# Starting semaphore credits for the head-output stores of the causal attention stage and for every progress semaphore of the six-layer local-attention/FFN stage

A Trainium2 kernel in raw Bass, reviewed for correctness before it was run.

## The reference

~~~python
import numpy as np
import jax
import jax.numpy as jnp
def _softmax(x, axis=-1):
    return jax.nn.softmax(x, axis=axis)
def _gelu(x):
    return jax.nn.gelu(x, approximate=True)
def _silu(x):
    return jax.nn.silu(x)
def _sigmoid(x):
    return jax.nn.sigmoid(x)
def _layernorm(x, axis=-1, eps=1e-05):
    m = jnp.mean(x, axis=axis, keepdims=True)
    v = jnp.var(x, axis=axis, keepdims=True)
    return (x - m) / jnp.sqrt(v + eps)
def _scatter_add(tgt, idx, src, axis=0):
    return tgt.at[idx].add(src)
def _segment_sum(src, seg, n):
    return jax.ops.segment_sum(src, seg, n)
kernel_name = 'mk_sandwich_d1_jaxref_r8_d8c8e3'
def setup_inputs(seed: int=0):
    np.random.seed(seed)
    _w = jnp.asarray
    def _L0_attn_setup():
        import jax, jax.numpy as jnp
        import numpy as np
        N_EMBD = 128
        N_HEAD = 16
        DK = N_EMBD // N_HEAD
        key = jax.random.key(seed)
        k1, k2, k3 = jax.random.split(key, 3)
        x = jax.random.normal(k1, (2, 256, N_EMBD), dtype=jnp.float32)
        w_attn = jax.random.normal(k2, (3 * N_EMBD, N_EMBD), dtype=jnp.float32) * N_EMBD ** (-0.5)
        w_proj = jax.random.normal(k3, (N_EMBD, N_EMBD), dtype=jnp.float32) * N_EMBD ** (-0.5)
        return {'x': x, 'w_attn': w_attn, 'w_proj': w_proj}
    _L0_attn_in = _L0_attn_setup()
    def _L0_ffn_setup():
        import jax, jax.numpy as jnp
        import numpy as np
        DIM = 128
        DEPTH = 6
        HEADS = 16
        DIM_HEAD = 64
        WINDOW = 32
        INNER = HEADS * DIM_HEAD
        DIM_INNER = int(DIM * 4 * 2 / 3)
        QK_SCALE = 8.0
        def shift_tokens(t):
            a, s = jnp.split(t, 2, -1)
            s = jnp.pad(s, ((0, 0), (1, 0), (0, 0)))[:, :-1]
            return jnp.concatenate([a, s], -1)
        def l2norm(t):
            return t / jnp.maximum(jnp.linalg.norm(t, axis=-1, keepdims=True), 1e-12)
        def rotate_half(x):
            x1, x2 = jnp.split(x, 2, -1)
            return jnp.concatenate([-x2, x1], -1)
        def rotary_tables(n):
            half = jnp.arange(0, DIM_HEAD, 2, dtype=jnp.float32)
            inv_freq = 1.0 / 10000.0 ** (half / DIM_HEAD)
            t = jnp.arange(n, dtype=jnp.float32)
            freqs = t[:, None] * inv_freq[None, :]
            freqs = jnp.concatenate([freqs, freqs], -1)
            base_scale = (half + 0.4 * DIM_HEAD) / (1.4 * DIM_HEAD)
            power = (t - n // 2) / (WINDOW // 2)
            scale = base_scale[None, :] ** power[:, None]
            scale = jnp.concatenate([scale, scale], -1)
            return (freqs, scale)
        def local_attention(q, k, v):
            b, h, n, d = q.shape
            w = WINDOW
            nw = n // w
            bq = q.reshape(b, h, nw, w, d)
            bk = k.reshape(b, h, nw, w, d)
            bv = v.reshape(b, h, nw, w, d)
            def look(t):
                p = jnp.pad(t, ((0, 0), (0, 0), (1, 0), (0, 0), (0, 0)))
                return jnp.concatenate([p[:, :, :nw], p[:, :, 1:]], axis=3)
            bk2, bv2 = (look(bk), look(bv))
            seq = jnp.arange(n).reshape(nw, w)
            seq_p = jnp.pad(seq, ((1, 0), (0, 0)), constant_values=-1)
            jt = jnp.concatenate([seq_p[:nw], seq_p[1:]], axis=1)
            it = seq[:, :, None]
            jb = jt[:, None, :]
            mask = (it < jb) | (it > jb + w) | (jb == -1)
            sim = jnp.einsum('bhwie,bhwje->bhwij', bq, bk2) * QK_SCALE
            sim = jnp.where(mask, -jnp.finfo(sim.dtype).max, sim)
            attn = jax.nn.softmax(sim, -1)
            out = jnp.einsum('bhwij,bhwje->bhwie', attn, bv2)
            return out.reshape(b, h, n, d)
        def attn_layer(x, Wqkv, qs, ksc, Wo):
            b, n, _ = x.shape
            qkv = x @ Wqkv
            q, k, v = jnp.split(qkv, 3, -1)
            sh = lambda t: t.reshape(b, n, HEADS, DIM_HEAD).transpose(0, 2, 1, 3)
            q, k, v = (sh(q), sh(k), sh(v))
            q = l2norm(q) * qs
            k = l2norm(k) * ksc
            freqs, scale = rotary_tables(n)
            cos, sin = (jnp.cos(freqs), jnp.sin(freqs))
            q = q * cos * scale + rotate_half(q) * sin * scale
            inv = 1.0 / scale
            k = k * cos * inv + rotate_half(k) * sin * inv
            out = local_attention(q, k, v)
            out = out.transpose(0, 2, 1, 3).reshape(b, n, INNER)
            return out @ Wo
        def ffn_layer(x, g, bln, W1, b1, W2, b2):
            mu = x.mean(-1, keepdims=True)
            var = ((x - mu) ** 2).mean(-1, keepdims=True)
            xn = (x - mu) / jnp.sqrt(var + 1e-05) * g + bln
            hg = xn @ W1 + b1
            a, gate = jnp.split(hg, 2, -1)
            return a * jax.nn.gelu(gate, approximate=False) @ W2 + b2
        key = jax.random.key(seed)
        ks = jax.random.split(key, 8)
        B, N = (2, 256)
        init = lambda k, shape: jax.random.normal(k, shape, jnp.float32) * 0.02
        return {'x': jax.random.normal(ks[0], (B, N, DIM), jnp.float32), 'Wqkv': init(ks[1], (DEPTH, DIM, 3 * INNER)), 'q_scale': jnp.ones((DEPTH, DIM_HEAD), jnp.float32), 'k_scale': jnp.ones((DEPTH, DIM_HEAD), jnp.float32), 'Wo': init(ks[2], (DEPTH, INNER, DIM)), 'ln_g': jnp.ones((DEPTH, DIM), jnp.float32), 'ln_b': jnp.zeros((DEPTH, DIM), jnp.float32), 'W1': init(ks[3], (DEPTH, DIM, 2 * DIM_INNER)), 'b1': jnp.zeros((DEPTH, 2 * DIM_INNER), jnp.float32), 'W2': init(ks[4], (DEPTH, DIM_INNER, DIM)), 'b2': jnp.zeros((DEPTH, DIM), jnp.float32)}
    _L0_ffn_in = _L0_ffn_setup()
    _d = {'L0_attn_x': _L0_attn_in['x'], 'L0_attn_w_attn': _L0_attn_in['w_attn'], 'L0_attn_w_proj': _L0_attn_in['w_proj'], 'L0_ffn_Wqkv': _L0_ffn_in['Wqkv'], 'L0_ffn_q_scale': _L0_ffn_in['q_scale'], 'L0_ffn_k_scale': _L0_ffn_in['k_scale'], 'L0_ffn_Wo': _L0_ffn_in['Wo'], 'L0_ffn_ln_g': _L0_ffn_in['ln_g'], 'L0_ffn_ln_b': _L0_ffn_in['ln_b'], 'L0_ffn_W1': _L0_ffn_in['W1'], 'L0_ffn_b1': _L0_ffn_in['b1'], 'L0_ffn_W2': _L0_ffn_in['W2'], 'L0_ffn_b2': _L0_ffn_in['b2']}
    _x0 = _d['L0_attn_x']
    _d['L0_attn_x'] = jax.random.normal(jax.random.fold_in(jax.random.key(seed), 1), (1, 2048, 128), dtype=_x0.dtype)
    del _x0
    return _d
def reference(L0_attn_x, L0_attn_w_attn, L0_attn_w_proj, L0_ffn_Wqkv, L0_ffn_q_scale, L0_ffn_k_scale, L0_ffn_Wo, L0_ffn_ln_g, L0_ffn_ln_b, L0_ffn_W1, L0_ffn_b1, L0_ffn_W2, L0_ffn_b2):
    def _L0_attn_ref(x, w_attn, w_proj):
        import jax, jax.numpy as jnp
        import numpy as np
        N_EMBD = 128
        N_HEAD = 16
        DK = N_EMBD // N_HEAD
        b, t, c = x.shape
        qkv = jnp.einsum('btc,oc->bto', x, w_attn)
        q, k, v = jnp.split(qkv, 3, axis=-1)
        q = q.reshape(b, t, N_HEAD, DK).transpose(0, 2, 1, 3)
        k = k.reshape(b, t, N_HEAD, DK).transpose(0, 2, 1, 3)
        v = v.reshape(b, t, N_HEAD, DK).transpose(0, 2, 1, 3)
        attn = jnp.einsum('bhqd,bhkd->bhqk', q, k) * DK ** (-0.5)
        mask = jnp.triu(jnp.ones((t, t), dtype=bool), k=1)
        attn = jnp.where(mask, -jnp.inf, attn)
        attn = jax.nn.softmax(attn, axis=-1)
        out = jnp.einsum('bhqk,bhkd->bhqd', attn, v)
        out = out.transpose(0, 2, 1, 3).reshape(b, t, c)
        out = jnp.einsum('btc,oc->bto', out, w_proj)
        return out
    def _L0_ffn_ref(x, Wqkv, q_scale, k_scale, Wo, ln_g, ln_b, W1, b1, W2, b2):
        import jax, jax.numpy as jnp
        import numpy as np
        DIM = 128
        DEPTH = 6
        HEADS = 16
        DIM_HEAD = 64
        WINDOW = 32
        INNER = HEADS * DIM_HEAD
        DIM_INNER = int(DIM * 4 * 2 / 3)
        QK_SCALE = 8.0
        def shift_tokens(t):
            a, s = jnp.split(t, 2, -1)
            s = jnp.pad(s, ((0, 0), (1, 0), (0, 0)))[:, :-1]
            return jnp.concatenate([a, s], -1)
        def l2norm(t):
            return t / jnp.maximum(jnp.linalg.norm(t, axis=-1, keepdims=True), 1e-12)
        def rotate_half(x):
            x1, x2 = jnp.split(x, 2, -1)
            return jnp.concatenate([-x2, x1], -1)
        def rotary_tables(n):
            half = jnp.arange(0, DIM_HEAD, 2, dtype=jnp.float32)
            inv_freq = 1.0 / 10000.0 ** (half / DIM_HEAD)
            t = jnp.arange(n, dtype=jnp.float32)
            freqs = t[:, None] * inv_freq[None, :]
            freqs = jnp.concatenate([freqs, freqs], -1)
            base_scale = (half + 0.4 * DIM_HEAD) / (1.4 * DIM_HEAD)
            power = (t - n // 2) / (WINDOW // 2)
            scale = base_scale[None, :] ** power[:, None]
            scale = jnp.concatenate([scale, scale], -1)
            return (freqs, scale)
        def local_attention(q, k, v):
            b, h, n, d = q.shape
            w = WINDOW
            nw = n // w
            bq = q.reshape(b, h, nw, w, d)
            bk = k.reshape(b, h, nw, w, d)
            bv = v.reshape(b, h, nw, w, d)
            def look(t):
                p = jnp.pad(t, ((0, 0), (0, 0), (1, 0), (0, 0), (0, 0)))
                return jnp.concatenate([p[:, :, :nw], p[:, :, 1:]], axis=3)
            bk2, bv2 = (look(bk), look(bv))
            seq = jnp.arange(n).reshape(nw, w)
            seq_p = jnp.pad(seq, ((1, 0), (0, 0)), constant_values=-1)
            jt = jnp.concatenate([seq_p[:nw], seq_p[1:]], axis=1)
            it = seq[:, :, None]
            jb = jt[:, None, :]
            mask = (it < jb) | (it > jb + w) | (jb == -1)
            sim = jnp.einsum('bhwie,bhwje->bhwij', bq, bk2) * QK_SCALE
            sim = jnp.where(mask, -jnp.finfo(sim.dtype).max, sim)
            attn = jax.nn.softmax(sim, -1)
            out = jnp.einsum('bhwij,bhwje->bhwie', attn, bv2)
            return out.reshape(b, h, n, d)
        def attn_layer(x, Wqkv, qs, ksc, Wo):
            b, n, _ = x.shape
            qkv = x @ Wqkv
            q, k, v = jnp.split(qkv, 3, -1)
            sh = lambda t: t.reshape(b, n, HEADS, DIM_HEAD).transpose(0, 2, 1, 3)
            q, k, v = (sh(q), sh(k), sh(v))
            q = l2norm(q) * qs
            k = l2norm(k) * ksc
            freqs, scale = rotary_tables(n)
            cos, sin = (jnp.cos(freqs), jnp.sin(freqs))
            q = q * cos * scale + rotate_half(q) * sin * scale
            inv = 1.0 / scale
            k = k * cos * inv + rotate_half(k) * sin * inv
            out = local_attention(q, k, v)
            out = out.transpose(0, 2, 1, 3).reshape(b, n, INNER)
            return out @ Wo
        def ffn_layer(x, g, bln, W1, b1, W2, b2):
            mu = x.mean(-1, keepdims=True)
            var = ((x - mu) ** 2).mean(-1, keepdims=True)
            xn = (x - mu) / jnp.sqrt(var + 1e-05) * g + bln
            hg = xn @ W1 + b1
            a, gate = jnp.split(hg, 2, -1)
            return a * jax.nn.gelu(gate, approximate=False) @ W2 + b2
        for i in range(DEPTH):
            x = attn_layer(shift_tokens(x), Wqkv[i], q_scale[i], k_scale[i], Wo[i]) + x
            x = ffn_layer(shift_tokens(x), ln_g[i], ln_b[i], W1[i], b1[i], W2[i], b2[i]) + x
        return x
    x = L0_attn_x
    x = x + _layernorm(_L0_attn_ref(_layernorm(x, axis=-1), L0_attn_w_attn, L0_attn_w_proj), axis=-1)
    x = x + _layernorm(_L0_ffn_ref(_layernorm(x, axis=-1), L0_ffn_Wqkv, L0_ffn_q_scale, L0_ffn_k_scale, L0_ffn_Wo, L0_ffn_ln_g, L0_ffn_ln_b, L0_ffn_W1, L0_ffn_b1, L0_ffn_W2, L0_ffn_b2), axis=-1)
    return x
_drawn_inputs = setup_inputs
def setup_inputs(seed=0):
    import zlib
    import numpy as np
    out = dict(_drawn_inputs(seed))
    spreads = {'L0_ffn_q_scale': (1.0, 0.6),
     'L0_ffn_k_scale': (1.0, 0.6),
     'L0_ffn_ln_g': (1.0, 0.6),
     'L0_ffn_ln_b': (0.0, 0.8),
     'L0_ffn_b1': (0.0, 0.8),
     'L0_ffn_b2': (0.0, 0.348)}
    factors = {'L0_ffn_W1': 4.519, 'L0_ffn_W2': 4.42}
    for name, (base, spread) in spreads.items():
        noise = np.random.default_rng([zlib.crc32(name.encode()), seed]).standard_normal(out[name].shape)
        drawn = base * np.exp(spread * noise) if base else spread * noise
        out[name] = jnp.asarray(drawn.astype(out[name].dtype))
    for name, factor in factors.items():
        out[name] = (out[name] * factor).astype(out[name].dtype)
    return out
~~~

## The kernel before

This version passed the check below.

Parts that the change does not touch are left out, as marked.

~~~python
from contextlib import ExitStack
import concourse.bass as bass
from concourse import mybir
F32 = mybir.dt.float32
BF16 = mybir.dt.bfloat16
ALU = mybir.AluOpType
ACT = mybir.ActivationFunctionType
AX = mybir.AxisListType
P = 128
WINDOW = 32
DIM_HEAD = 64
QK_SCALE = 8.0
LN_EPS = 1e-5
NORM_EPS = 1e-12
MASKED = -1e30
LOWEST = -3e38
BANK = 512
PARTS = 3
HEADS1 = 16
def sandwich_kernel(nc, x_in, w_attn, w_proj, wqkv, q_scale, k_scale, wo, ln_g, ln_b, w1, b1, w2, b2,
                    rot_tables, halo_factor, window_mask, out):
    T, C = x_in.shape[1], x_in.shape[2]
    NT = T // P
    NCH = T // BANK
    DK = C // HEADS1
    DEPTH = wqkv.shape[0]
    INNER = wqkv.shape[2] // 3
    HEADS = INNER // DIM_HEAD
    PAIRS = HEADS // 2
    FF = w2.shape[1]
    NF = 3
    FW = [(FF + NF - 1) // NF] * (NF - 1)
    FW.append(FF - sum(FW))
    FO = [sum(FW[:j]) for j in range(NF)]
    NW = P // WINDOW
# ... lines 36 to 50 left out
    with outer:
        def alloc(ctx):
            def sb(name, shape, dt=F32):
                return ctx.enter_context(nc.sbuf_tensor(name, shape, dt))
            def ps(name, shape, dt=F32):
                return ctx.enter_context(nc.psum_tensor(name, shape, dt))
            def sem(name):
                made = ctx.enter_context(nc.semaphore(name))
# ... lines 59 to 62 left out
        q_parts = nc.dram_tensor("q_parts", [PARTS, P, T], BF16, kind="Internal").ap()
        k_parts = nc.dram_tensor("k_parts", [PARTS, P, T], BF16, kind="Internal").ap()
        o_heads = nc.dram_tensor("o_heads", [HEADS1, DK + 1, T], F32, kind="Internal").ap()
# ... lines 66 to 75 left out
        Y = sb("Y", [P, T + 1])
# ... lines 77 to 103 left out
        with ExitStack() as ctx:
# ... lines 105 to 121 left out
            NQK = 2 * NCH
            NTURN = (NT + 4) // 4
            with nc.Block() as block:
# ... lines 125 to 188 left out
                def _(pe):
                    pe.wait_ge(const_made, 9)
                    pe.wait_ge(w_loaded, 32)
                    for n in range(NTURN):
# ... lines 193 to 196 left out
                        for j in range(4):
                            src = w_rows[:, j, :] if n == 0 else yrow[:, 4 * (n - 1) + j, :]
                            last = pe.transpose(turned[n % 2][:, j * P:(j + 1) * P], src, ident[:])
                        last.then_inc(turn_full, 1)
                    for u in range(NQK):
                        pe.wait_ge(turn_free, u // 2 + 2)
                        if u >= 2:
                            pe.wait_ge(r1_made, u - 1)
                        pe.matmul(proj[u % 2][:], w_t[:, u % 2, :], xn_t[:, u // 2 * BANK:(u // 2 + 1) * BANK],
                                  start=True, stop=True).then_inc(proj_full, 1)
                    for n in range(NT // 4):
                        if n >= 2:
# ... lines 209 to 215 left out
        with ExitStack() as ctx:
            sb, ps, sem1 = alloc(ctx)
            ROWS = PARTS * PARTS * DK
            MROW = 96
            KROWS = MROW + PARTS
# ... lines 221 to 242 left out
            o_stored = [sem1(f"o_stored{s}") for s in range(2)]
            max_units = [(i, kc) for i in range(NT) for kc in range(i // 4 + 1)]
            pv_units = [(c, j) for c in range(NCH) for j in range(4 * c + 4)]
            U = len(pv_units)
            assert len(max_units) == U
            PV_LAG = 2
            SPAN = U // 2
            FIRST = U // 4
            assert U % 4 == 0
            with nc.Block() as block:
                @block.sync
                def _(sp):
                    sp.wait_ge(rows_set, 4)
                    def load(h, s, free=True):
                        if free:
                            sp.wait_ge(rows_set, 4)
                            sp.wait_ge(pv_done, U * (h - 1))
                        for b in range(PARTS):
                            r0 = b * PARTS * DK
                            sp.dma_start(Qh[s][r0:r0 + PARTS * DK, :],
                                         q_parts[:, bass.ds(h * DK, DK), :]).then_inc(qk_loaded, 16)
                            for a in range(PARTS):
                                sp.dma_start(Kh[s][r0 + a * DK:r0 + (a + 1) * DK, :],
                                             k_parts[b, bass.ds(h * DK, DK), :]).then_inc(qk_loaded, 16)
                    def place_max(h, s):
# ... lines 268 to 271 left out
                    def store(h, s):
                        sp.wait_ge(o_free, NCH * (h + 1))
                        sp.dma_start(o_heads[bass.ds(h, 1), :, :].rearrange("a d t -> (a d) t"),
                                     Oh[s][:]).then_inc(o_stored[s], 16)
                    load(0, 0, False)
                    load(1, 1, False)
# ... lines 278 to 283 left out
                            h = it * 2 + (1 + r)
                            place_max(h + 1, r)
                            store(h, 1 - r)
                            load(h + 2, 1 - r)
                    h = HEADS1 - 3
                    place_max(h + 1, 0)
                    store(h, 1)
                    load(h + 2, 1)
                    place_max(h + 2, 1)
                    store(h + 1, 0)
                    store(h + 2, 1)
                    for s in range(2):
                        sp.wait_ge(o_stored[s], 16 * (HEADS1 // 2))
                @block.gpsimd
                def _(g):
                    g.memset(Vh[0][:], 1.0).then_inc(vh_made, 1)
                    g.memset(Vh[1][:], 1.0).then_inc(vh_made, 1)
                    g.wait_ge(vh_made, 2)
                    for s in range(2):
                        g.tensor_copy(Vh[s][:, :, 0:DK], v_all[:, :, s * DK:(s + 1) * DK]).then_inc(vh_made, 1)
                    with loop(g, 0, HEADS1 // 2 - 1) as it:
                        for s in range(2):
                            h = it * 2 + s
                            g.wait_ge(pv_done, U * (h + 1))
                            g.tensor_copy(Vh[s][:, :, 0:DK],
                                          v_all[:, :, bass.ds((h + 2) * DK, DK)]).then_inc(vh_made, 1)
                @block.vector
                def _(v):
# ... lines 312 to 316 left out
                    def maxima(h, s, u):
                        i, kc = max_units[u]
                        n = BANK if kc < i // 4 else P * (i % 4 + 1)
                        v.wait_ge(sc_full, h * U + (u + 1))
                        v.tensor_reduce(mpart[s][:, i, kc:kc + 1], sc_bank[u % 2][:, 0:n], AX.X,
                                        ALU.max).then_inc(sc_free, 1)
# ... lines 323 to 333 left out
                        v.wait_ge(n1, h + 1)
                        v.scalar_tensor_tensor(out=nrest[s][:], in0=mt, scalar=-1.0, in1=nm[s][:, 0, :],
                                               op0=ALU.mult, op1=ALU.subtract).then_inc(n2, 1)
                        v.wait_ge(n2, h + 1)
                        v.tensor_copy(nm[s][:, 1, :], nrest[s][:]).then_inc(n3, 1)
                        v.wait_ge(n3, h + 1)
                        v.tensor_tensor(nm[s][:, 2, :], nrest[s][:], nm[s][:, 1, :],
                                        ALU.subtract).then_inc(n4, 1)
                    def take_out(h, s, c, before):
                        last = pv_units.index((c, 4 * c + 3))
                        v.wait_ge(pv_done, h * U + (last + 1))
                        if c == 0 and (not isinstance(h, int) or h >= 2):
                            v.wait_ge(o_stored[s], 16 * before)
                        v.tensor_copy(Oh[s][:, c * BANK:(c + 1) * BANK],
                                      o_bank[c % 2][0:DK + 1, :]).then_inc(o_free, 1)
                    def step(h, s, with_max, with_pv, before=0):
                        for u in range(U):
                            if with_max and FIRST <= u < FIRST + SPAN:
                                for k in range(2):
                                    maxima(h + 1, 1 - s, 2 * (u - FIRST) + k)
                            if with_max and u == FIRST + SPAN:
                                row_max(h + 1, 1 - s)
                                split_max(h + 1, 1 - s)
                            if with_pv and pv_units[u][0] > 0 and pv_units[u][1] == 3:
                                take_out(h, s, pv_units[u][0] - 1, before)
# ... lines 359 to 382 left out
                def _(pe):
                    def scores_qk(h, s, u):
# ... lines 385 to 394 left out
                        if last:
                            mm = pe.matmul(sc_bank[u % 2][:, n - P:n], ident_bf[:], mask_qk[:], start=False,
                                           stop=True, skip_group_check=True)
                        mm.then_inc(sc_full, 1)
                    def turn_max(h, s):
                        pe.wait_ge(m_made, h + 1)
# ... lines 401 to 519 left out
        with ExitStack() as ctx:
            sb, ps, sem2 = alloc(ctx)
            NCHK = INNER // BANK
            HC = BANK // DIM_HEAD
            PC = PAIRS // NCHK
            QKC = 2 * NCHK
            KW = WINDOW + P
# ... lines 527 to 537 left out
            Z = sb("Z", [P, T + 1])
# ... lines 539 to 550 left out
            G = PC * 2
# ... lines 552 to 570 left out
            def fbank(j, k):
                return (sb_ if j == 1 else pj)[k]
            def per(name, count):
                return [sem2(f"{name}{m}") for m in range(count)]
            inits = sem2("inits")
# ... lines 576 to 585 left out
            halo_made, odd_made = sem2("halo_made"), sem2("odd_made")
            sc_full, sc_max, sc_taken, exped, den_made, rden_made, prob_made = (
                per(x, 2) for x in ("wsc_full", "sc_max", "sc_taken", "exped", "den_made", "rden_made", "prob_made"))
            pt_full, pt_taken = per("pt_full", 2), per("pt_taken", 2)
            pv_full, pv_taken = per("pv_full", 4), per("pv_taken", 4)
            wo_full, z_made = sem2("wo_full"), sem2("z_made")
            y_made = sem2("y_made")
            f_shifted, f_turned, f_stats, f_mv, f_eps, f_rstd, f_rows, f_back, f_xn = (
                sem2(x) for x in ("f_shifted", "f_turned", "f_stats", "f_mv", "f_eps", "f_rstd", "f_rows",
                                  "f_back", "f_xn"))
            gate_full, val_full, gated, hid_made = (per(x, NF) for x in ("gate_full", "val_full", "gated", "hid_made"))
            f_out = sem2("f_out")
            def earlier(n, i):
                return n if isinstance(i, int) and i == 0 else n - 1
            def run_tiles(eng, l, first, both, second):
                base = l * NT
                first(base, 0, 0)
                with loop(eng, 0, NT // 2 - 1) as it:
                    for s in range(2):
                        i = it * 2 + s
                        both(base + i, i, s)
                both(base + (NT - 2), NT - 2, 0)
                second(base + (NT - 1), NT - 1, 1)
            def run_chunks(eng, l, norm, step, mlp):
                base = l * NCH
                norm(base, 0)
                if NCH > 1:
                    with loop(eng, 0, NCH - 1) as c:
                        step(base + c, c)
                mlp(base + (NCH - 1), NCH - 1)
            with nc.Block() as block:
                @block.sync
                def _(sp):
                    sp.dma_start(rot[:], rot_tables.rearrange("(n p) (k d) -> p n k d", p=P, k=4)).then_inc(consts_loaded, 16)
                    sp.dma_start(halo_col[:], halo_factor).then_inc(consts_loaded, 16)
                    sp.dma_start(wmask_f[:], window_mask).then_inc(consts_loaded, 16)
                    def shift_values(n, s):
                        sp.wait_ge(v_made[0], n + 1)
                        sp.wait_ge(v_made[1], n + 1)
                        sp.dma_start(v_odd[s][WINDOW:P, :], v_even[s][0:P - WINDOW, :]).then_inc(odd_made, 16)
                        sp.dma_start(v_odd[s][0:WINDOW, :], v_even[1 - s][P - WINDOW:P, :]).then_inc(odd_made, 16)
                    def load_attention(l):
                        sp.wait_ge(consts_loaded, 48)
                        sp.wait_ge(z_made, l * NT)
                        sp.wait_ge(tabled, l * NT)
                        wl = bass.ds(l, 1)
                        for k, src in enumerate((q_scale, q_scale, k_scale, k_scale)):
                            sp.dma_start(qk_scales[:, k, :], src[wl, :].broadcast_to([P, DIM_HEAD])).then_inc(attn_w, 16)
                        sp.dma_start(wqkv_sb[:], wqkv[wl, :, :].rearrange("a c n -> (a c) n")).then_inc(attn_w, 16)
                        sp.dma_start(wo_sb[:], wo[wl, :, :].rearrange("a (n p) c -> p (a n) c", p=P)).then_inc(attn_w, 16)
                    def load_ffn(l):
                        sp.wait_ge(consts_loaded, 48)
                        sp.wait_ge(y_made, l * NCH + NCH)
                        wl = bass.ds(l, 1)
                        for dst, src in ((g_col, ln_g), (b_col, ln_b), (b2_col, b2)):
                            sp.dma_start(dst[:], src[wl, :].rearrange("a p -> p a")).then_inc(ffn_w, 16)
                        for k in range(2):
                            for j in range(NF):
                                sp.dma_start(b1_col[0:FW[j], k, j:j + 1],
                                             b1[wl, k * FF + FO[j]:k * FF + FO[j] + FW[j]].rearrange("a p -> p a")
                                             ).then_inc(ffn_w, 16)
                        sp.dma_start(w1_sb[:], w1[wl, :, :].rearrange("a c n -> (a c) n")).then_inc(ffn_w, 16)
                        for j in range(NF):
                            sp.dma_start(w2_sb[0:FW[j], j, :],
                                         w2[wl, FO[j]:FO[j] + FW[j], :].rearrange("a c n -> (a c) n")).then_inc(ffn_w, 16)
                    with loop(sp, 0, DEPTH) as l:
                        load_attention(l)
                        shift_values(l * NT, 0)
                        load_ffn(l)
                        with loop(sp, 0, NT // 2 - 1) as it:
                            for s in range(2):
                                shift_values(l * NT + it * 2 + (s + 1), 1 - s)
                        shift_values(l * NT + (NT - 1), 1)
                    for q, count in ((consts_loaded, 3), (attn_w, 6 * DEPTH), (ffn_w, 13 * DEPTH),
                                     (odd_made, 2 * NT * DEPTH)):
                        sp.wait_ge(q, 16 * count)
                @block.gpsimd
                def _(g):
                    g.memset(kt[1][:], 0.0).then_inc(inits, 1)
                    g.memset(v_even[1][:], 0.0).then_inc(inits, 1)
                    g.memset(qbd[:], 0.0).then_inc(inits, 1)
                    g.memset(ptbd[:], 0.0).then_inc(inits, 1)
                    def make_table(n, i, s):
                        g.wait_ge(attn_w, (layer[0] + 1) * (16 * 6))
                        g.wait_ge(cos_done[QKC - 1], earlier(n, i))
                        g.tensor_tensor(tab[s][:], rot[:, bass.ds(i, 1), :, :].rearrange("p a k d -> p (a k) d"),
                                        qk_scales[:], ALU.mult).then_inc(tabled, 1)
                    layer = [None]
                    def power(n, m):
                        g.wait_ge(clamped[m], n + 1)
                        g.tensor_tensor(rnorm[m][:], ssum[m][:], minus_half[:, 0:HC], ALU.pow).then_inc(rsqrted[m], 1)
                    def sines(n, m, s):
                        g.wait_ge(normed[m], n + 1)
                        g.wait_ge(turn_full[m], n)
                        k = 2 * (m // NCHK) + 1
                        table = tab[s][:, k, :].rearrange("p (t d) -> p t d", t=2).unsqueeze(1)
                        src = qk_n[m][:].rearrange("p h (t d) -> p h t d", t=2)
                        dst = prod_s[m][:].rearrange("p h (t d) -> p h t d", t=2)
                        g.tensor_tensor(dst[:, :, ::-1, :], src, table.broadcast_to([P, HC, 2, DIM_HEAD // 2]),
                                        ALU.mult).then_inc(sin_done[m], 1)
                    def normalise(n, b):
                        g.wait_ge(rden_made[b], n + 1)
                        g.wait_ge(pt_full[b], n)
                        g.tensor_tensor(probs[b][:], ssx[b][:],
                                        rden[b][:].unsqueeze(2).broadcast_to([P, G, 2 * WINDOW]),
                                        ALU.mult).then_inc(prob_made[b], 1)
                    def first(n, i, s):
                        make_table(n, i, s)
# ... lines 694 to 707 left out
                        normalise(n, 0)
                        normalise(n, 1)
                    def norm(n, c):
                        g.wait_ge(f_eps, n + 1)
                        g.tensor_tensor(frstd[:], frstd[:], minus_half[:, 0:4], ALU.pow).then_inc(f_rstd, 1)
                    g.wait_ge(consts_loaded, 48)
                    with loop(g, 0, DEPTH) as l:
                        layer[0] = l
                        run_tiles(g, l, first, both, second)
                        run_chunks(g, l, norm, lambda n, c: norm(n + 1, c + 1), lambda n, c: None)
                @block.vector
                def _(v):
                    v.memset(Z[:, 0:1], 0.0)
                    v.wait_ge(consts_loaded, 48)
                    v.tensor_copy(wmask[:], wmask_f[:]).then_inc(mask_made, 1)
                    for c in range(NCH):
                        v.memset(xr[:, 0, c:c + 1], 0.0).then_inc(y_made, 1)
                    half = P // 2
                    layer = [None]
                    def shift_tile(n, i, s):
                        chunks = NCH if not isinstance(i, int) else i // 4 + 1
                        v.wait_ge(y_made, layer[0] * NCH + chunks)
                        v.wait_ge(proj_full[5], earlier(n, i))
                        v.tensor_copy(xs[s][0:half, :], Y[0:half, bass.ds(i * P + 1, P)])
                        v.tensor_copy(xs[s][half:P, :], Y[half:P, bass.ds(i * P, P)]).then_inc(shifted, 1)
                    def sums(n, m):
                        v.wait_ge(squared[m], n + 1)
                        v.tensor_reduce(ssum[m][:], squares[m][:], AX.X, ALU.add).then_inc(summed[m], 1)
                        v.wait_ge(summed[m], n + 1)
                        v.tensor_scalar(ssum[m][:], ssum[m][:], NORM_EPS ** 2, None, ALU.max).then_inc(clamped[m], 1)
                    def scale(n, m):
                        v.wait_ge(rsqrted[m], n + 1)
                        v.wait_ge(sin_done[m], n)
                        src = pj[m % 2][:].rearrange("p (h d) -> p h d", h=HC)
                        v.tensor_tensor(qk_n[m][:], src, rnorm[m][:].unsqueeze(2).broadcast_to([P, HC, DIM_HEAD]),
                                        ALU.mult).then_inc(normed[m], 1)
                    def cosines(n, m, s):
                        v.wait_ge(normed[m], n + 1)
                        v.wait_ge(turn_full[m], n)
                        v.wait_ge(tabled, n + 1)
                        k = 2 * (m // NCHK)
                        v.tensor_tensor(prod_c[m][:], qk_n[m][:],
                                        tab[s][:, k, :].unsqueeze(1).broadcast_to([P, HC, DIM_HEAD]),
                                        ALU.mult).then_inc(cos_done[m], 1)
                    def halo(n, s):
                        for m in range(NCHK, QKC):
                            v.wait_ge(turn_taken[m], n)
                        v.wait_ge(sc_full[1], n - 1 if s is not None and not first_tile[0] else n)
                        v.tensor_scalar(kt[s][:, :, 0:WINDOW], kt[1 - s][:, :, P:KW], halo_col[:, 0:1], None,
                                        ALU.mult).then_inc(halo_made, 1)
                    first_tile = [False]
                    def soft_in(n, b):
                        v.wait_ge(sc_full[b], n + 1)
                        src = sb_[b][:].rearrange("p (g k) -> p g k", g=G)
                        v.tensor_reduce(smax[b][:], src, AX.X, ALU.max).then_inc(sc_max[b], 1)
                        v.wait_ge(sc_max[b], n + 1)
                        v.wait_ge(prob_made[b], n)
                        v.tensor_tensor(ssx[b][:], src, smax[b][:].unsqueeze(2).broadcast_to([P, G, 2 * WINDOW]),
                                        ALU.subtract).then_inc(sc_taken[b], 1)
                    def soft_sum(n, b):
                        v.wait_ge(exped[b], n + 1)
                        v.tensor_reduce(den[b][:], ssx[b][:], AX.X, ALU.add).then_inc(den_made[b], 1)
                        v.wait_ge(den_made[b], n + 1)
                        v.reciprocal(rden[b][:], den[b][:]).then_inc(rden_made[b], 1)
                    def add_stream(n, i):
                        v.wait_ge(wo_full, n + 1)
                        v.tensor_tensor(Z[:, bass.ds(i * P + 1, P)], ub[0][:, 0:P], Y[:, bass.ds(i * P + 1, P)],
                                        ALU.add).then_inc(z_made, 1)
                    def first(n, i, s):
                        shift_tile(n, 0, 0)
# ... lines 778 to 856 left out
                def _(a):
# ... lines 858 to 866 left out
                    def take_q(n, m):
# ... lines 868 to 870 left out
                        for h in range(2):
                            rows = slice(h * half, (h + 1) * half)
                            last = a.activation(qbd[rows, m * PC:(m + 1) * PC, :, h, :],
                                                tb[m % 2][rows, :].rearrange("p (a w q) -> p a w q", a=PC, w=NW), ACT.Copy)
                        last.then_inc(turn_taken[m], 1)
                    def take_k(n, i, m, s):
                        a.wait_ge(turn_full[m], n + 1)
                        a.wait_ge(halo_made, n)
                        a.wait_ge(sc_full[1], earlier(n, i))
                        k = m - NCHK
                        a.activation(kt[s][:, k * PC:(k + 1) * PC, WINDOW:KW],
                                     tb[m % 2][:].rearrange("p (a t) -> p a t", a=PC), ACT.Copy).then_inc(turn_taken[m], 1)
                    def exps(n, b):
                        a.wait_ge(sc_taken[b], n + 1)
                        a.activation(ssx[b][:], ssx[b][:], ACT.Exp, scale=QK_SCALE).then_inc(exped[b], 1)
                    def take_pt(n, b):
                        a.wait_ge(pt_full[b], n + 1)
                        a.wait_ge(pv_full[3], n)
                        half = P // 2
                        for w in range(2):
                            rows = slice(w * half, (w + 1) * half)
                            last = a.activation(ptbd[rows, b * PC:(b + 1) * PC, :, w, :],
                                                ub[b][rows, :].rearrange("p (a g q) -> p a g q", a=PC, g=2), ACT.Copy)
                        last.then_inc(pt_taken[b], 1)
                    def take_o(n, u):
                        a.wait_ge(pv_full[u], n + 1)
                        a.wait_ge(wo_full, n)
                        half = P // 2
                        for h in range(2):
                            rows = slice(h * half, (h + 1) * half)
                            src = ub[u % 2][rows, :].rearrange("p (aw h q) -> p aw h q", h=2, q=2 * WINDOW)[:, :, h, :]
                            last = a.activation(ot[rows, 2 * u:2 * u + 2, :].rearrange("p a (w q) -> p (a w) q", w=2),
                                                src, ACT.Copy)
                        last.then_inc(pv_taken[u], 1)
                    def first(n, i, s):
                        for m in range(QKC):
# ... lines 907 to 928 left out
                        take_o(n, 2)
                        take_o(n, 3)
                        take_k(n + 1, i + 1, 2, 1 - s)
                        take_k(n + 1, i + 1, 3, 1 - s)
                    def second(n, i, s):
                        exps(n, 0)
                        exps(n, 1)
                        take_pt(n, 0)
                        take_pt(n, 1)
                        for u in range(4):
                            take_o(n, u)
                    def shift(l, n, c):
                        a.wait_ge(z_made, l * NT + (NT if not isinstance(c, int) else 4 * c + 4))
                        half = P // 2
                        a.activation(sx[0:half, :], Z[0:half, bass.ds(c * BANK + 1, BANK)], ACT.Copy)
                        a.activation(sx[half:P, :], Z[half:P, bass.ds(c * BANK, BANK)], ACT.Copy).then_inc(f_shifted, 1)
                    def scale_rows(n):
                        a.wait_ge(f_back, n + 1)
                        a.activation(xn[:], tb[1][:], ACT.Identity, bias=b_col[:, 0:1],
                                     scale=g_col[:, 0:1]).then_inc(f_xn, 1)
                    def gelu(n, j):
                        a.wait_ge(gate_full[j], n + 1)
                        a.activation(gate[j][0:FW[j], :], fbank(j, 0)[0:FW[j], :], ACT.Gelu,
                                     bias=b1_col[0:FW[j], 1, j:j + 1]).then_inc(gated[j], 1)
                    a.wait_ge(inits, 4)
                    with loop(a, 0, DEPTH) as l:
                        def norm(n, c):
                            shift(l, n, c)
                            scale_rows(n)
                        def step(n, c):
                            gelu(n, 0)
                            shift(l, n + 1, c + 1)
                            gelu(n, 1)
                            gelu(n, 2)
                            a.wait_ge(val_full[NF - 1], n + 1)
                            scale_rows(n + 1)
                        def mlp(n, c):
# ... lines 966 to 971 left out
                def _(pe):
                    def project(n, m, s, l0=None):
                        if m == 0:
                            pe.wait_ge(shifted, n + 1)
                        if m < 2:
                            pe.wait_ge(v_made[m], n)
                        else:
                            pe.wait_ge(normed[m - 2], n + 1)
                        pe.matmul(pj[m % 2][:], xs[s][:], wqkv_sb[:, m * BANK:(m + 1) * BANK], start=True,
                                  stop=True).then_inc(proj_full[m], 1)
                    def turn(n, m):
                        pe.wait_ge(cos_done[m], n + 1)
                        pe.wait_ge(sin_done[m], n + 1)
                        if m < 2:
                            pe.wait_ge(turn_taken[m + 2], n)
                        else:
                            pe.wait_ge(turn_taken[m - 2], n + 1)
                        for a in range(PC):
                            for k, src in enumerate((prod_c, prod_s)):
                                last = pe.matmul(tb[m % 2][:, a * P:(a + 1) * P],
                                                 src[m][:].rearrange("p h d -> p (h d)")[:, a * P:(a + 1) * P], ident[:],
                                                 start=(k == 0), stop=(k == 1), is_transpose=True, skip_group_check=True)
                        last.then_inc(turn_full[m], 1)
                    def scores(n, i, b, s):
                        pe.wait_ge(sc_taken[b], n)
                        for m in (b, b + 2):
                            pe.wait_ge(turn_taken[m], n + 1)
                        pe.wait_ge(halo_made, n + 1)
                        even = s == 0
                        which = (i // 2 if isinstance(i, int) else None) if even else 1
# ... lines 1002 to 1004 left out
                        for a in range(PC):
                            pair = b * PC + a
                            for g in range(2):
                                for w in range(2):
                                    win = 2 * w + g
                                    col = (2 * a + w) * 2 * WINDOW
                                    last = pe.matmul(sb_[b][64 * g:64 * g + 64, col:col + 2 * WINDOW],
                                                     qbd[:, pair, win, :, :].rearrange("p h q -> p (h q)"),
                                                     kt[s][:, pair, win * WINDOW:win * WINDOW + 2 * WINDOW],
                                                     start=False, stop=True, skip_group_check=True)
                        last.then_inc(sc_full[b], 1)
                    def turn_probs(n, b):
                        pe.wait_ge(prob_made[b], n + 1)
                        if b == 0:
                            pe.wait_ge(z_made, n)
# ... lines 1020 to 1085 left out
                    def turn_in(n):
                        pe.wait_ge(f_shifted, n + 1)
                        for k in range(4):
                            last = pe.transpose(tb[0][:, k * P:(k + 1) * P], sx[:, k * P:(k + 1) * P], ident[:])
                        last.then_inc(f_turned, 1)
                    def turn_back(n):
                        pe.wait_ge(f_rows, n + 1)
                        for k in range(4):
                            last = pe.transpose(tb[1][:, k * P:(k + 1) * P], xr[:, k, :], ident[:])
                        last.then_inc(f_back, 1)
                    def feature(n, j):
                        if j == 0:
                            pe.wait_ge(f_xn, n + 1)
                        if j == NF - 1:
                            pe.wait_ge(gated[0], n + 1)
                            pe.wait_ge(hid_made[0], n + 1)
                        else:
                            last_user = NF - 1 if j == 0 else j
                            pe.wait_ge(hid_made[last_user], n)
                        for k, full in ((0, gate_full), (1, val_full)):
                            col = (FF if k == 0 else 0) + FO[j]
                            pe.matmul(fbank(j, k)[0:FW[j], :], w1_sb[:, col:col + FW[j]], xn[:], start=True,
                                      stop=True).then_inc(full[j], 1)
                    def output(n):
                        for j in range(NF):
                            pe.wait_ge(hid_made[j], n + 1)
                        pe.wait_ge(y_made, n + NCH)
                        for j in range(NF):
                            last = pe.matmul(ub[0][:], w2_sb[0:FW[j], j, :], hid[j][0:FW[j], :], start=(j == 0),
                                             stop=(j == NF - 1))
                        last.then_inc(f_out, 1)
                    def norm(n, c):
                        turn_in(n)
                        turn_back(n)
                    def step(n, c):
                        feature(n, 0)
                        turn_in(n + 1)
                        feature(n, 1)
                        feature(n, 2)
                        turn_back(n + 1)
                        output(n)
                    def mlp(n, c):
                        for j in range(NF):
                            feature(n, j)
                        output(n)
                    pe.wait_ge(mask_made, 1)
                    pe.wait_ge(inits, 4)
                    with loop(pe, 0, DEPTH) as l:
                        pe.wait_ge(attn_w, (l + 1) * (16 * 6))
                        base = l * NT
                        first(base, 0, 0)
                        with loop(pe, 0, NT // 2 - 1) as it:
                            pair_index[0] = it
                            for s in range(2):
                                both(base + (it * 2 + s), it * 2 + s, s)
                        both(base + (NT - 2), NT - 2, 0)
                        second(base + (NT - 1), NT - 1, 1)
                        for b in range(2):
                            pe.wait_ge(v_made[b], base + NT)
                            pe.wait_ge(sc_taken[b], base + NT)
                            pe.wait_ge(turn_taken[2 + b], base + NT)
                        pe.wait_ge(z_made, base + NT)
                        pe.wait_ge(ffn_w, (l + 1) * (16 * 13))
                        run_chunks(pe, l, norm, step, mlp)
# ... lines 1150 to 1187 left out
def shape_constants(T):
# ... lines 1189 to 1201 left out
    factor = np.tile(base ** (P / (WINDOW // 2)), 2 * 2).astype(np.float32)[:, None]
# ... lines 1203 to 1208 left out
_INS = ["L0_attn_x", "L0_attn_w_attn", "L0_attn_w_proj", "L0_ffn_Wqkv", "L0_ffn_q_scale", "L0_ffn_k_scale",
        "L0_ffn_Wo", "L0_ffn_ln_g", "L0_ffn_ln_b", "L0_ffn_W1", "L0_ffn_b1", "L0_ffn_W2", "L0_ffn_b2"]
def build(nc, inputs):
# ... lines 1212 to 1216 left out
    args = [nc.dram_tensor(n, a.shape, mybir.dt.from_np(a.dtype), kind="ExternalInput").ap()
            for n, a in arrays.items()]
    out = nc.dram_tensor("out_0_dram", shape, F32, kind="ExternalOutput").ap()
# ... lines 1220 to 1229 left out
~~~

## The change

The change gives each progress semaphore a starting credit, so that a wait which used to ask for zero on the first tile, chunk or head now asks for a real, already posted count. Each credit is posted once, before the loops, by the engine that later increments that semaphore: 1 for compute semaphores, 32 for `odd_made`, and 16 for each `o_stored[s]`. The tile and chunk counters then start at `l * NT + 1` and `l * NCH + 1`. Waits written from the layer index rather than from the counter get the same offset by hand.

~~~diff
--- before.py
+++ after.py
@@ -251,8 +251,10 @@
             assert U % 4 == 0
             with nc.Block() as block:
                 @block.sync
                 def _(sp):
+                    for s in range(2):
+                        sp.sem_inc(o_stored[s], 16)
                     sp.wait_ge(rows_set, 4)
                     def load(h, s, free=True):
                         if free:
                             sp.wait_ge(rows_set, 4)
@@ -292,9 +294,9 @@
                     place_max(h + 2, 1)
                     store(h + 1, 0)
                     store(h + 2, 1)
                     for s in range(2):
-                        sp.wait_ge(o_stored[s], 16 * (HEADS1 // 2))
+                        sp.wait_ge(o_stored[s], 16 * (HEADS1 // 2 + 1))
                 @block.gpsimd
                 def _(g):
                     g.memset(Vh[0][:], 1.0).then_inc(vh_made, 1)
                     g.memset(Vh[1][:], 1.0).then_inc(vh_made, 1)
@@ -342,9 +344,9 @@
                     def take_out(h, s, c, before):
                         last = pv_units.index((c, 4 * c + 3))
                         v.wait_ge(pv_done, h * U + (last + 1))
                         if c == 0 and (not isinstance(h, int) or h >= 2):
-                            v.wait_ge(o_stored[s], 16 * before)
+                            v.wait_ge(o_stored[s], 16 * before + 16)
                         v.tensor_copy(Oh[s][:, c * BANK:(c + 1) * BANK],
                                       o_bank[c % 2][0:DK + 1, :]).then_inc(o_free, 1)
                     def step(h, s, with_max, with_pv, before=0):
                         for u in range(U):
@@ -594,29 +596,44 @@
                 sem2(x) for x in ("f_shifted", "f_turned", "f_stats", "f_mv", "f_eps", "f_rstd", "f_rows",
                                   "f_back", "f_xn"))
             gate_full, val_full, gated, hid_made = (per(x, NF) for x in ("gate_full", "val_full", "gated", "hid_made"))
             f_out = sem2("f_out")
+            ahead = {
+                "sync": [(odd_made, 32)],
+                "gpsimd": [(q, 1) for q in (tabled, *rsqrted, *sin_done, *prob_made, f_rstd)],
+                "vector": [(q, 1) for q in (shifted, *summed, *clamped, *normed, *cos_done, halo_made, *sc_max,
+                                            *sc_taken, *den_made, *rden_made, z_made, y_made, f_stats, f_mv,
+                                            f_eps, f_rows, *hid_made)],
+                "scalar": [(q, 1) for q in (*squared, *v_made, *turn_taken, *exped, *pt_taken, *pv_taken,
+                                            f_shifted, f_xn, *gated)],
+                "tensor": [(q, 1) for q in (*proj_full, *turn_full, *sc_full, *pt_full, *pv_full, wo_full,
+                                            f_turned, f_back, *gate_full, *val_full, f_out)],
+            }
+            def start_ahead(eng, name):
+                for q, count in ahead[name]:
+                    eng.sem_inc(q, count)
             def earlier(n, i):
                 return n if isinstance(i, int) and i == 0 else n - 1
             def run_tiles(eng, l, first, both, second):
-                base = l * NT
+                base = l * NT + 1
                 first(base, 0, 0)
                 with loop(eng, 0, NT // 2 - 1) as it:
                     for s in range(2):
                         i = it * 2 + s
                         both(base + i, i, s)
                 both(base + (NT - 2), NT - 2, 0)
                 second(base + (NT - 1), NT - 1, 1)
             def run_chunks(eng, l, norm, step, mlp):
-                base = l * NCH
+                base = l * NCH + 1
                 norm(base, 0)
                 if NCH > 1:
                     with loop(eng, 0, NCH - 1) as c:
                         step(base + c, c)
                 mlp(base + (NCH - 1), NCH - 1)
             with nc.Block() as block:
                 @block.sync
                 def _(sp):
+                    start_ahead(sp, "sync")
                     sp.dma_start(rot[:], rot_tables.rearrange("(n p) (k d) -> p n k d", p=P, k=4)).then_inc(consts_loaded, 16)
                     sp.dma_start(halo_col[:], halo_factor).then_inc(consts_loaded, 16)
                     sp.dma_start(wmask_f[:], window_mask).then_inc(consts_loaded, 16)
                     def shift_values(n, s):
@@ -625,18 +642,18 @@
                         sp.dma_start(v_odd[s][WINDOW:P, :], v_even[s][0:P - WINDOW, :]).then_inc(odd_made, 16)
                         sp.dma_start(v_odd[s][0:WINDOW, :], v_even[1 - s][P - WINDOW:P, :]).then_inc(odd_made, 16)
                     def load_attention(l):
                         sp.wait_ge(consts_loaded, 48)
-                        sp.wait_ge(z_made, l * NT)
-                        sp.wait_ge(tabled, l * NT)
+                        sp.wait_ge(z_made, l * NT + 1)
+                        sp.wait_ge(tabled, l * NT + 1)
                         wl = bass.ds(l, 1)
                         for k, src in enumerate((q_scale, q_scale, k_scale, k_scale)):
                             sp.dma_start(qk_scales[:, k, :], src[wl, :].broadcast_to([P, DIM_HEAD])).then_inc(attn_w, 16)
                         sp.dma_start(wqkv_sb[:], wqkv[wl, :, :].rearrange("a c n -> (a c) n")).then_inc(attn_w, 16)
                         sp.dma_start(wo_sb[:], wo[wl, :, :].rearrange("a (n p) c -> p (a n) c", p=P)).then_inc(attn_w, 16)
                     def load_ffn(l):
                         sp.wait_ge(consts_loaded, 48)
-                        sp.wait_ge(y_made, l * NCH + NCH)
+                        sp.wait_ge(y_made, l * NCH + (NCH + 1))
                         wl = bass.ds(l, 1)
                         for dst, src in ((g_col, ln_g), (b_col, ln_b), (b2_col, b2)):
                             sp.dma_start(dst[:], src[wl, :].rearrange("a p -> p a")).then_inc(ffn_w, 16)
                         for k in range(2):
@@ -649,19 +666,20 @@
                             sp.dma_start(w2_sb[0:FW[j], j, :],
                                          w2[wl, FO[j]:FO[j] + FW[j], :].rearrange("a c n -> (a c) n")).then_inc(ffn_w, 16)
                     with loop(sp, 0, DEPTH) as l:
                         load_attention(l)
-                        shift_values(l * NT, 0)
+                        shift_values(l * NT + 1, 0)
                         load_ffn(l)
                         with loop(sp, 0, NT // 2 - 1) as it:
                             for s in range(2):
-                                shift_values(l * NT + it * 2 + (s + 1), 1 - s)
-                        shift_values(l * NT + (NT - 1), 1)
+                                shift_values(l * NT + it * 2 + (s + 2), 1 - s)
+                        shift_values(l * NT + NT, 1)
                     for q, count in ((consts_loaded, 3), (attn_w, 6 * DEPTH), (ffn_w, 13 * DEPTH),
-                                     (odd_made, 2 * NT * DEPTH)):
+                                     (odd_made, 2 * NT * DEPTH + 2)):
                         sp.wait_ge(q, 16 * count)
                 @block.gpsimd
                 def _(g):
+                    start_ahead(g, "gpsimd")
                     g.memset(kt[1][:], 0.0).then_inc(inits, 1)
                     g.memset(v_even[1][:], 0.0).then_inc(inits, 1)
                     g.memset(qbd[:], 0.0).then_inc(inits, 1)
                     g.memset(ptbd[:], 0.0).then_inc(inits, 1)
@@ -716,8 +734,9 @@
                         run_tiles(g, l, first, both, second)
                         run_chunks(g, l, norm, lambda n, c: norm(n + 1, c + 1), lambda n, c: None)
                 @block.vector
                 def _(v):
+                    start_ahead(v, "vector")
                     v.memset(Z[:, 0:1], 0.0)
                     v.wait_ge(consts_loaded, 48)
                     v.tensor_copy(wmask[:], wmask_f[:]).then_inc(mask_made, 1)
                     for c in range(NCH):
@@ -725,9 +744,9 @@
                     half = P // 2
                     layer = [None]
                     def shift_tile(n, i, s):
                         chunks = NCH if not isinstance(i, int) else i // 4 + 1
-                        v.wait_ge(y_made, layer[0] * NCH + chunks)
+                        v.wait_ge(y_made, layer[0] * NCH + (chunks + 1))
                         v.wait_ge(proj_full[5], earlier(n, i))
                         v.tensor_copy(xs[s][0:half, :], Y[0:half, bass.ds(i * P + 1, P)])
                         v.tensor_copy(xs[s][half:P, :], Y[half:P, bass.ds(i * P, P)]).then_inc(shifted, 1)
                     def sums(n, m):
@@ -937,9 +956,9 @@
                         take_pt(n, 1)
                         for u in range(4):
                             take_o(n, u)
                     def shift(l, n, c):
-                        a.wait_ge(z_made, l * NT + (NT if not isinstance(c, int) else 4 * c + 4))
+                        a.wait_ge(z_made, l * NT + ((NT if not isinstance(c, int) else 4 * c + 4) + 1))
                         half = P // 2
                         a.activation(sx[0:half, :], Z[0:half, bass.ds(c * BANK + 1, BANK)], ACT.Copy)
                         a.activation(sx[half:P, :], Z[half:P, bass.ds(c * BANK, BANK)], ACT.Copy).then_inc(f_shifted, 1)
                     def scale_rows(n):
@@ -949,8 +968,9 @@
                     def gelu(n, j):
                         a.wait_ge(gate_full[j], n + 1)
                         a.activation(gate[j][0:FW[j], :], fbank(j, 0)[0:FW[j], :], ACT.Gelu,
                                      bias=b1_col[0:FW[j], 1, j:j + 1]).then_inc(gated[j], 1)
+                    start_ahead(a, "scalar")
                     a.wait_ge(inits, 4)
                     with loop(a, 0, DEPTH) as l:
                         def norm(n, c):
                             shift(l, n, c)
@@ -1127,13 +1147,14 @@
                     def mlp(n, c):
                         for j in range(NF):
                             feature(n, j)
                         output(n)
+                    start_ahead(pe, "tensor")
                     pe.wait_ge(mask_made, 1)
                     pe.wait_ge(inits, 4)
                     with loop(pe, 0, DEPTH) as l:
                         pe.wait_ge(attn_w, (l + 1) * (16 * 6))
-                        base = l * NT
+                        base = l * NT + 1
                         first(base, 0, 0)
                         with loop(pe, 0, NT // 2 - 1) as it:
                             pair_index[0] = it
                             for s in range(2):
~~~

## The check

The check is the build for the chip, then a run in the instruction-level simulator with its race detector on. The run must end, and the outputs must be finite and agree with the reference within bounds. The ways it can end:

A. it passes
B. a data race: two accesses to the same memory (SBUF, PSUM or DRAM) that nothing orders, a PSUM bank conflict among them
C. a semaphore race: a wait that different increments can meet, or an increment or clear that is not ordered with a wait and can change what the wait sees
D. deadlock or hang: instructions wait on each other for ever, whether the build finds the cycle, the simulator stops, or the run times out
E. NaN or inf turns up in an output or on the way
F. wrong values: finite, but they differ from the reference by more than the check allows
G. a read of memory that was never written or still holds another tile's data, or an access out of bounds
H. the build refuses the kernel: no space, an operand or instruction that the hardware rules do not allow, or a check of the builder such as low-precision accumulation
I. the chip stops the program with an error

## The review, before the run

**Stage 1, `o_stored`.** SP posts 16 per slot before anything else. `store` adds 16 per head, eight heads per slot. The last wait asks for `16 * (HEADS1 // 2 + 1)` = 144 = 16 + 8·16. `take_out` asks for `16 * before + 16`, so the first reuse needs 32, which is the credit plus one completed store. With `before` at 0 the credit alone satisfies it. The store that could also raise the count follows `o_free` from the same `take_out`, so it cannot come early.

**Coverage of the credits.** Each semaphore that a visible wait compares with `n` was checked against `ahead`.
- The tile phase is covered: `tabled`, `shifted`, `proj_full`, `squared` to `normed`, `cos_done`, `sin_done`, `turn_*`, `halo_made`, the softmax set, `pt_*`, `pv_*`, `v_made`, `wo_full` and `z_made`.
- The FFN phase is covered: all nine `f_` names, `gate_full`, `val_full`, `gated`, `hid_made`, `f_out` and `y_made`.
- Left at zero are `consts_loaded`, `attn_w`, `ffn_w`, `inits` and `mask_made`. Their waits use fixed or layer counts and do not move.

**Counters.** `run_tiles`, `run_chunks` and PE's own `base = l * NT + 1` all move by one. PE's phase-end waits use `base + NT` = `l*NT + 17`, which is the credit plus 16(l+1) tiles. With NT = 16, SP passes l·16+1 first, then l·16 + 2·it + s + 2 for it = 0..6 (2 to 15), then l·16+16. That is sixteen consecutive values with unchanged slot parity.

**Waits written from `l`.**
- `load_attention` asks for `l * NT + 1` on both `z_made` and `tabled`.
- `load_ffn` asks for `l * NCH + (NCH + 1)`. After the credit and the four memsets `y_made` is 5, so layer 0 passes at 5 and layer 1 needs 9.
- `shift_tile` adds one to `chunks`. For layer 1, tile 0 it asks for 4 + 1 + 1 = 6, meaning the credit, four memsets and the first chunk of layer 0.
- `shift` asks for `4c + 4 + 1` on `z_made`, or all 17 in the loop.
- `output` asks for `n + NCH` with the shifted `n`: 5 for the first chunk.

**`odd_made`.** Each `shift_values` adds 32 and the credit is 32. Any wait of the form 32·(n + constant) therefore keeps its meaning. The final wait is 16·(2·16·6 + 2) = 3104 = 32 + 96·32.

**Deadlock at the start.** Waits for zero are now waits for one. SP, GpSimd and Vector post before any visible wait of that block. Scalar posts before `inits`, and PE posts before `mask_made`. No credit depends on another engine, so no cycle forms.

**Semaphore ordering.** Credit and later increments share an issuing engine, and the credit comes first in program order. No second engine is introduced as an incrementer in the visible code. The credits sit outside the layer loops, so they are posted once. The old block already incremented at once from two engines (the `consts_loaded` DMAs and the `inits` memsets), which makes an unordered clear at block entry unlikely.

**Memory ordering.** A threshold and its count rise together, so each wait denotes the same producing instruction as before. Halo still uses `n - 1` or `n` on `sc_full[1]`. Visible buffer indices use `i`, `c` and `s`, never `n`, so addresses, PSUM groups and numerics are unchanged.

**Least trust.** `sp.sem_inc` on `odd_made` and `o_stored` mixes a sequencer increment with DMA completions. The Trainium skill's page on DMA bandwidth and descriptors advises a dedicated DMA semaphore that is zero at its first DMA use. The values stay multiples of 16 and the credit precedes the DMA in the same stream, so the arithmetic holds unless a tool enforces that advice. A second doubt is a wait in the omitted vector, scalar or PE lines that counts from `l` or from a multiple such as `4 * n`. The visible style passes `n` throughout, and the visible exceptions were all adjusted.

Chances: A 83%, B 2%, C 5%, D 4%, E 0.5%, F 1%, G 0.5%, H 3%, I 1%.

Forecast: A

## The result

The version passed the check.

## Which parts matter

Each of these was run through the same check:

- the change without its part at lines 255 to 346 (from `sp.wait_ge(rows_set, 4)`) of the kernel before: passed the check
- the change without its part at lines 619 to 638 (from `sp.dma_start(rot[:], rot_tables.rearrange("(n p) (k d) -> p n k d", p=`) of the kernel before: deadlocked ("DeadlockException: Deadlock detected! / simulate(): machine quiescent with 28 timeline(s) still parked — deadlock: /   core 0 I-3490: parked on SemWait { wait: SyncWait { sync_type: semaphore, id: 198, ant_name: Some("v_made0"), wait_mode: sem_ge_reg, wait_value: None, wait_reg: Some("SP_tmp_3487") }, receive_overhead_ns: 0 }")
- the change without its part at lines 720 to 941 (from `v.memset(Z[:, 0:1], 0.0)`) of the kernel before: deadlocked ("DeadlockException: Deadlock detected! / simulate(): machine quiescent with 11 timeline(s) still parked — deadlock: /   core 0 I-3471: parked on SemWait { wait: SyncWait { sync_type: semaphore, id: 245, ant_name: Some("z_made"), wait_mode: sem_ge_reg, wait_value: None, wait_reg: Some("SP_tmp_3468") }, receive_overhead_ns: 0 }")

## Why

The change is a re-basing. Every count that gains a credit also gains the same offset in every printed wait on it. Where a credit and its offsets were not removed together, the run hung.

**Stage 1, `o_stored`.** The credit is `sp.sem_inc(o_stored[s], 16)`. The two waits become `16 * before + 16` and `16 * (HEADS1 // 2 + 1)`, which is 144 = 16 + 8·16. Lines 255 to 346 hold the credit and both waits. The run without them passed, so this part is consistent both with and without the credit. Raising the last wait without adding the credit would ask for 144 where only 128 arrive (not run).

**Vector's credits.** The part at lines 720 to 941 holds `start_ahead(v, "vector")` and two waits, in `shift_tile` and `shift`. Without it `load_attention` still asks for `l * NT + 1`, which is 1 in layer 0, while `z_made` stands at 0.
- In SP's order this wait comes before the six DMAs that raise `attn_w`.
- In PE's order `pe.wait_ge(attn_w, (l + 1) * (16 * 6))` comes before `first(base, 0, 0)`.
- In Vector's order `v.wait_ge(wo_full, n + 1)` comes before the add that raises `z_made`. With `n` starting at 1 it asks for 2, and PE's credit gives only 1.

So SP waits for Vector, Vector for PE, and PE for SP. The tool names SP parked on `z_made`, as this predicts. In the full change the credit alone meets that first wait.

**SP's credit.** The part at lines 619 to 638 holds `start_ahead(sp, "sync")` and the `z_made`, `tabled` and `y_made` waits of the two load functions. Without it `odd_made` starts 32 short, while the tile counters elsewhere still start at 1. The run hung with SP parked on `v_made0`. The printed place for that wait is `sp.wait_ge(v_made[0], n + 1)`, which in SP's order stands before the two DMAs that raise `odd_made`. A reader of `odd_made` that finds it 32 short could close a cycle with it. The other engines' readers of `odd_made` and the producer of `v_made` are in lines left out, and the wait value sits in a register. The exact holder and trip are therefore not settled.

**Waits written from `l`.** These are not moved by the new `base`, so a missed one is the likeliest slip.
- `load_ffn` asks for `l * NCH + (NCH + 1)`. With `NCH` 4 that is 5 in layer 0, the credit plus four memsets, and 9 in layer 1. Left at 8, the layer-1 wait would be met by the credit, the four memsets and three chunks, so it would no longer vouch for the last chunk. In SP's order `shift_values(l * NT + 1, 0)` stands before it and already waits for layer 1's first values, so what a miss would do is not settled (no run removes this offset alone).
- `shift` asks for `4 * c + 4` plus 1. Left as before, the credit and three tiles would meet it in layer 0, so the wait alone would no longer vouch for the fourth tile of the chunk (not run by itself; other waits earlier in Scalar's order may still cover that tile).
- `load_attention` and `shift_tile` carry the same offset.

**Trip counts.** SP's sixteen `shift_values` calls per layer pass l·16+1, then l·16+2 to l·16+15, then l·16+16. The last `odd_made` wait is 16·(2·16·6 + 2) = 3104 = 32 + 96·32.

**Posting order.** Each engine calls `start_ahead` before its first printed wait in the block and outside the layer loop. No credit waits for another engine, and each posts once.

**Not settled.** No run leaves out GpSimd's, Scalar's or PE's credits alone, or the `+ 1` on `base`. That the left-out waits all count from `n` is inferred from the pass and not proved by it, since a wait that is one count too weak need not fail a run.

## On a chip

The Trainium skill's page "DMA: Bandwidth & Descriptors" says that a DMA semaphore must be 0 at its first DMA use. Here `o_stored` starts at 16 and `odd_made` at 32, raised by `sem_inc` before any DMA touches them. The simulator accepted this, and nothing shown tests it on a chip.

## The review in hindsight

The forecast was right. The deciding step was to split the waits into those that move with `n` and those "written from `l`", and to check most of the latter with numbers: 5 and 9 for `load_ffn`, 6 for layer 1 in `shift_tile`, 17 in `shift`. The coverage list of `ahead` against the printed waits was the other half, and the two hanging runs show that it was the right thing to check.

The doubt about `sem_inc` on DMA semaphores was raised and kept small, and the check did not object. The doubt about left-out waits was stated openly.

One trace could be added to a step that was right. "Deadlock at the start" closes the matter with "No credit depends on another engine, so no cycle forms", without tracing what a missing credit would do. Following `load_attention` through `attn_w`, PE and `wo_full` would have shown that the `z_made` credit carries the start of the whole block.

## What to carry to other kernels

When a semaphore is given a starting credit, list every wait on it and sort them into those that follow the shifted counter and those built from another index or a constant; the second kind must be moved by hand. Treat the credit and its waits as one unit: the runs above passed with both the stage-1 credit and its waits removed, and hung where a credit was gone while other waits still counted on it. For a semaphore that DMAs also raise, remember the skill page's rule that it be 0 at first DMA use, even when the simulator accepts otherwise.
